# Placement of the scatter-window adds relative to the output-statistics chain on the Vector engine in the last edge iterations

A Trainium2 kernel in raw Bass, reviewed for correctness before it was run.

## The reference

~~~python
import numpy as np
import jax
import jax.numpy as jnp
def _softmax(x, axis=-1):
    return jax.nn.softmax(x, axis=axis)
def _gelu(x):
    return jax.nn.gelu(x, approximate=True)
def _silu(x):
    return jax.nn.silu(x)
def _sigmoid(x):
    return jax.nn.sigmoid(x)
def _layernorm(x, axis=-1, eps=1e-05):
    m = jnp.mean(x, axis=axis, keepdims=True)
    v = jnp.var(x, axis=axis, keepdims=True)
    return (x - m) / jnp.sqrt(v + eps)
def _scatter_add(tgt, idx, src, axis=0):
    return tgt.at[idx].add(src)
def _segment_sum(src, seg, n):
    return jax.ops.segment_sum(src, seg, n)
kernel_name = 'mk_gnn_preln_d1_gnn_r8_0c8c36'
def setup_inputs(seed: int=0):
    np.random.seed(seed)
    _w = jnp.asarray
    def _rec_inputs():
        import jax
        import jax.numpy as jnp
        _gk = jax.random.key(seed)
        x = -0.0005121 + 1.001 * jax.random.normal(jax.random.fold_in(_gk, 1), (12500, 64), jnp.float32)
        src = jax.random.randint(jax.random.fold_in(_gk, 2), (200000,), 0, 12500, jnp.int32)
        dst = jnp.minimum((12500 * jax.random.uniform(jax.random.fold_in(_gk, 3), (200000,)) ** 2.0).astype(jnp.int32), 99999)
        _o = jnp.argsort(dst, stable=True)
        src = src[_o]
        dst = dst[_o]
        edge_attr_64 = 0.000189758 + 1.00013 * jax.random.normal(jax.random.fold_in(_gk, 12), (200000, 64), jnp.float32)
        return (x, src, dst, edge_attr_64)
    x, src, dst, edge_attr_64 = _rec_inputs()
    def _L0_gnn_setup():
        import jax, jax.numpy as jnp
        import numpy as np
        N, E, H, G = (6250, 100000, 64, 256)
        HID = 64
        EPS = 1e-05
        def _mk_mlp(key, n_in, n_out, hid=HID):
            ks = jax.random.split(key, 8)
            def lin(k, i, o):
                s = 1.0 / np.sqrt(i)
                return (jax.random.uniform(k, (i, o), jnp.float32, -s, s), jnp.zeros((o,), jnp.float32))
            w0, b0 = lin(ks[0], n_in, hid)
            w1, b1 = lin(ks[1], hid, hid)
            w2, b2 = lin(ks[2], hid, hid)
            g = jnp.ones((hid,), jnp.float32)
            be = jnp.zeros((hid,), jnp.float32)
            wo, bo = lin(ks[3], hid, n_out)
            return (w0, b0, w1, b1, w2, b2, g, be, wo, bo)
        def _mlp(h, w0, b0, w1, b1, w2, b2, g, be, wo, bo):
            h = jax.nn.relu(h @ w0 + b0)
            h = jax.nn.relu(h @ w1 + b1)
            h = jax.nn.relu(h @ w2 + b2)
            mu = jnp.mean(h, axis=-1, keepdims=True)
            var = jnp.mean(jnp.square(h - mu), axis=-1, keepdims=True)
            h = (h - mu) / jnp.sqrt(var + EPS) * g + be
            return h @ wo + bo
        key = jax.random.key(seed)
        ks = jax.random.split(key, 8)
        d = {}
        d['x'] = jax.random.normal(ks[0], (N, H), jnp.float32)
        d['edge_index'] = jax.random.randint(ks[1], (2, E), 0, N, dtype=jnp.int32)
        d['edge_attr'] = jax.random.normal(ks[2], (E, H), jnp.float32)
        d['u'] = jax.random.normal(ks[3], (G, H), jnp.float32)
        d['batch'] = jnp.sort(jax.random.randint(ks[4], (N,), 0, G, dtype=jnp.int32))
        p1 = _mk_mlp(ks[5], 2 * H, H)
        p2 = _mk_mlp(ks[6], 3 * H, H)
        names1 = ['w1_0', 'b1_0', 'w1_1', 'b1_1', 'w1_2', 'b1_2', 'g1', 'be1', 'w1_o', 'b1_o']
        names2 = ['w2_0', 'b2_0', 'w2_1', 'b2_1', 'w2_2', 'b2_2', 'g2', 'be2', 'w2_o', 'b2_o']
        for n, v in zip(names1, p1):
            d[n] = v
        for n, v in zip(names2, p2):
            d[n] = v
        return d
    _L0_gnn_all = _L0_gnn_setup()
    _L0_gnn_in = {k: v for k, v in _L0_gnn_all.items() if k in ('u', 'w1_0', 'b1_0', 'w1_1', 'b1_1', 'w1_2', 'b1_2', 'g1', 'be1', 'w1_o', 'b1_o', 'w2_0', 'b2_0', 'w2_1', 'b2_1', 'w2_2', 'b2_2', 'g2', 'be2', 'w2_o', 'b2_o')}
    del _L0_gnn_all
    return {'x': x, 'src': src, 'dst': dst, 'edge_attr_64': edge_attr_64, 'L0_gnn_u': _L0_gnn_in['u'], 'L0_gnn_w1_0': _L0_gnn_in['w1_0'], 'L0_gnn_b1_0': _L0_gnn_in['b1_0'], 'L0_gnn_w1_1': _L0_gnn_in['w1_1'], 'L0_gnn_b1_1': _L0_gnn_in['b1_1'], 'L0_gnn_w1_2': _L0_gnn_in['w1_2'], 'L0_gnn_b1_2': _L0_gnn_in['b1_2'], 'L0_gnn_g1': _L0_gnn_in['g1'], 'L0_gnn_be1': _L0_gnn_in['be1'], 'L0_gnn_w1_o': _L0_gnn_in['w1_o'], 'L0_gnn_b1_o': _L0_gnn_in['b1_o'], 'L0_gnn_w2_0': _L0_gnn_in['w2_0'], 'L0_gnn_b2_0': _L0_gnn_in['b2_0'], 'L0_gnn_w2_1': _L0_gnn_in['w2_1'], 'L0_gnn_b2_1': _L0_gnn_in['b2_1'], 'L0_gnn_w2_2': _L0_gnn_in['w2_2'], 'L0_gnn_b2_2': _L0_gnn_in['b2_2'], 'L0_gnn_g2': _L0_gnn_in['g2'], 'L0_gnn_be2': _L0_gnn_in['be2'], 'L0_gnn_w2_o': _L0_gnn_in['w2_o'], 'L0_gnn_b2_o': _L0_gnn_in['b2_o']}
def reference(x, src, dst, edge_attr_64, L0_gnn_u, L0_gnn_w1_0, L0_gnn_b1_0, L0_gnn_w1_1, L0_gnn_b1_1, L0_gnn_w1_2, L0_gnn_b1_2, L0_gnn_g1, L0_gnn_be1, L0_gnn_w1_o, L0_gnn_b1_o, L0_gnn_w2_0, L0_gnn_b2_0, L0_gnn_w2_1, L0_gnn_b2_1, L0_gnn_w2_2, L0_gnn_b2_2, L0_gnn_g2, L0_gnn_be2, L0_gnn_w2_o, L0_gnn_b2_o):
    import jax
    import jax.numpy as jnp
    def _L0_gnn_ref(x, edge_index, edge_attr, u, batch, w1_0, b1_0, w1_1, b1_1, w1_2, b1_2, g1, be1, w1_o, b1_o, w2_0, b2_0, w2_1, b2_1, w2_2, b2_2, g2, be2, w2_o, b2_o):
        import jax, jax.numpy as jnp
        import numpy as np
        N, E, H, G = (6250, 100000, 64, 256)
        HID = 64
        EPS = 1e-05
        def _mk_mlp(key, n_in, n_out, hid=HID):
            ks = jax.random.split(key, 8)
            def lin(k, i, o):
                s = 1.0 / np.sqrt(i)
                return (jax.random.uniform(k, (i, o), jnp.float32, -s, s), jnp.zeros((o,), jnp.float32))
            w0, b0 = lin(ks[0], n_in, hid)
            w1, b1 = lin(ks[1], hid, hid)
            w2, b2 = lin(ks[2], hid, hid)
            g = jnp.ones((hid,), jnp.float32)
            be = jnp.zeros((hid,), jnp.float32)
            wo, bo = lin(ks[3], hid, n_out)
            return (w0, b0, w1, b1, w2, b2, g, be, wo, bo)
        def _mlp(h, w0, b0, w1, b1, w2, b2, g, be, wo, bo):
            h = jax.nn.relu(h @ w0 + b0)
            h = jax.nn.relu(h @ w1 + b1)
            h = jax.nn.relu(h @ w2 + b2)
            mu = jnp.mean(h, axis=-1, keepdims=True)
            var = jnp.mean(jnp.square(h - mu), axis=-1, keepdims=True)
            h = (h - mu) / jnp.sqrt(var + EPS) * g + be
            return h @ wo + bo
        row, col = (edge_index[0], edge_index[1])
        msg = jnp.concatenate([x[row], edge_attr], axis=1)
        msg = _mlp(msg, w1_0, b1_0, w1_1, b1_1, w1_2, b1_2, g1, be1, w1_o, b1_o)
        agg = jax.ops.segment_sum(msg, col, num_segments=x.shape[0])
        h = jnp.concatenate([x, agg, u[batch]], axis=1)
        return x + _mlp(h, w2_0, b2_0, w2_1, b2_1, w2_2, b2_2, g2, be2, w2_o, b2_o)
    edge_index = jnp.stack([src, dst])
    batch0 = jnp.zeros((12500,), jnp.int32)
    h = jnp.maximum(_layernorm(x, axis=-1), 0.0)
    x = x + _L0_gnn_ref(h, edge_index, edge_attr_64, L0_gnn_u, batch0, L0_gnn_w1_0, L0_gnn_b1_0, L0_gnn_w1_1, L0_gnn_b1_1, L0_gnn_w1_2, L0_gnn_b1_2, L0_gnn_g1, L0_gnn_be1, L0_gnn_w1_o, L0_gnn_b1_o, L0_gnn_w2_0, L0_gnn_b2_0, L0_gnn_w2_1, L0_gnn_b2_1, L0_gnn_w2_2, L0_gnn_b2_2, L0_gnn_g2, L0_gnn_be2, L0_gnn_w2_o, L0_gnn_b2_o)
    return x
_drawn_inputs = setup_inputs
def setup_inputs(seed=0):
    import zlib
    import numpy as np
    out = dict(_drawn_inputs(seed))
    spreads = {'L0_gnn_b1_0': (0.0, 0.1),
     'L0_gnn_b1_1': (0.0, 0.1),
     'L0_gnn_b1_2': (0.0, 0.1),
     'L0_gnn_g1': (1.0, 0.2),
     'L0_gnn_be1': (0.0, 0.1),
     'L0_gnn_b1_o': (0.0, 0.1),
     'L0_gnn_b2_0': (0.0, 0.367),
     'L0_gnn_b2_1': (0.0, 0.1),
     'L0_gnn_b2_2': (0.0, 0.1),
     'L0_gnn_g2': (1.0, 0.2),
     'L0_gnn_be2': (0.0, 0.1),
     'L0_gnn_b2_o': (0.0, 0.1)}
    factors = {}
    for name, (base, spread) in spreads.items():
        noise = np.random.default_rng([zlib.crc32(name.encode()), seed]).standard_normal(out[name].shape)
        drawn = base * np.exp(spread * noise) if base else spread * noise
        out[name] = jnp.asarray(drawn.astype(out[name].dtype))
    for name, factor in factors.items():
        out[name] = (out[name] * factor).astype(out[name].dtype)
    return out
~~~

## The kernel before

This version passed the check below.

Parts that the change does not touch are left out, as marked.

~~~python
import concourse.bass as bass
from concourse import mybir
from contextlib import ExitStack
def weight_columns():
    at, c = {}, 0
    for name, n in (("l0h", 128), ("l0e", 128), ("l1", 128), ("l2", 128), ("bias1", 3), ("n1", 128), ("n2", 128),
                    ("l0", 64), ("n0", 64), ("w1o", 64), ("w2a", 64), ("w2u", 64), ("w2o", 64), ("bias2", 3),
                    ("col", 6), ("bo", 64)):
        at[name] = (c, n)
        c += n
    return at, c
def gnn_layer(nc, x, src, dst, edge_attr, packed, out):
    f32, i32 = mybir.dt.float32, mybir.dt.int32
    ALU, ACT, AX = mybir.AluOpType, mybir.ActivationFunctionType, mybir.AxisListType
    P = 128
    N, H = x.shape
    E = src.shape[0]
    EPS = 1e-5
    TILES = 8
    HALF = TILES // 2
    GROUP = TILES * P
    CHUNK = 2 * P
    CPG = GROUP // CHUNK
    WIN = 64
    GROUPS = 2 * -(-E // (2 * GROUP))
    FULL = E // GROUP
    assert FULL == GROUPS - 1 and E % 2 == 0 and GROUPS >= 6
    CHUNKS = GROUPS * CPG
    CBLK = -(-CHUNKS // P)
    NODES = HALF * P
    NBLK = -(-N // NODES)
    LASTP = (N - (NBLK - 1) * NODES) // HALF
    assert (N - (NBLK - 1) * NODES) % HALF == 0 and NBLK > 1
    PAIRS = -(-NBLK // 2)
    NBE = 2 * PAIRS
    AGGW = NBE * NODES + WIN
    NPT = HALF // 2
    PARTS = 2 * NBE
    T0 = 4
    assert GROUPS > PARTS + 9
    PAD = -float(1 << 22)
    SLOW = 64
    assert E % SLOW == 0
    REALC = -(-E // CHUNK)
    TAILC = REALC - FULL * CPG
    TABK = -(-CBLK // 2)
    TABS = 2 * TABK
    NATS = sum(1 for n in (E // (P * CHUNK), E % (P * CHUNK) // CHUNK, E % CHUNK) if n)
    WC = 4
    XSTEP = -(-(NBLK - 1) // 6)
    XPIECES = [(b, min(b + XSTEP, NBLK - 1)) for b in range(0, NBLK - 1, XSTEP)]
    AT, COLS = weight_columns()
    ALLT = NPT + 2 * TILES
    NODE_T, RAW_T, OUT_T = 0, NPT, NPT + TILES
    ZSPLIT = AGGW * 2 // 5 // 64 * 64
    OUTS = [sum(16 * ((min(2 * q + 2, NBLK) - 2 * q > (2 * q + 2 >= NBLK)) + (2 * q + 2 >= NBLK))
                for q in range(PAIRS) if q % 2 == k) for k in range(2)]
    ctx = ExitStack()
    with ctx:
        def sb(name, shape, dt=f32):
            return ctx.enter_context(nc.sbuf_tensor(name, shape, dt))
        def sem(name):
            return ctx.enter_context(nc.semaphore(name))
# ... lines 64 to 113 left out
        def bank(name):
            return ctx.enter_context(nc.psum_tensor(name, [P, 512], f32))
        ps_ta, ps_tb, ps_l0, ps_l1, ps_l2, ps_agg = (bank(n) for n in ("ta", "tb", "l0", "l1", "l2", "agg"))
        ps_t2 = [bank("t2a"), bank("t2b")]
        AW = CPG * WIN
# ... lines 119 to 151 left out
        s_oh = sem("s_oh")
        s_agg = sem("s_agg")
        s_add = sem("s_add")
        s_dve = sem("s_dve")
# ... lines 156 to 177 left out
        def chunks_in(g):
            return TAILC if isinstance(g, int) and g == GROUPS - 1 else CPG
        def span(i):
            if not isinstance(i, int) or i >= T0:
                return NODE_T, ALLT
            return RAW_T, ALLT if i > 0 else OUT_T
# ... lines 184 to 203 left out
        def _(sp):
# ... lines 205 to 222 left out
            for g in range(2):
                sp.dma_start(rows[:, g, 1, :, :].rearrange("p (c t) d -> p c (t d)", t=2),
                             attr_rows(g * GROUP, CPG, P)).then_inc(s_attr[g], 16)
            sp.wait_ge(s_zero, 1)
            with nc.allow_non_contiguous_dma("one value of each chunk"):
                sp.dma_start(base_row[0:1, 0:REALC],
                             dst.rearrange("(o e) -> o e", o=1)[:, 0:(REALC - 1) * CHUNK + 1:CHUNK]).then_inc(s_base, 16)
            def load_attr(g, k):
                sp.wait_ge(s_trb, g - 1)
                sp.dma_start(rows[:, k, 1, :, :].rearrange("p (c t) d -> p c (t d)", t=2),
                             attr_rows(g * GROUP, CPG, P)).then_inc(s_attr[k], 16)
            def load_x(pieces):
                for b0, b1 in pieces:
# ... lines 236 to 281 left out
        def _(pool):
            pool.memset(nat[:, 0, CBLK - 1, :], 0).then_inc(s_natm, 1)
            pool.memset(nat[:, 1, CBLK - 1, :], int(PAD)).then_inc(s_natm, 1)
            pool.memset(ident[:, :], 0.0)
            pool.memset(drop63[:, :], 0.0)
# ... lines 287 to 337 left out
        def _(act):
            act.dma_start(w[:, :], packed).then_inc(s_w, 16)
            act.wait_ge(s_zero, 1)
            for c0 in range(ZSPLIT, AGGW, NODES):
                n = min(NODES, AGGW - c0)
                last = act.activation(node_in[0:H, c0:c0 + n], zeros[:, 0:n], ACT.Copy)
            last.then_inc(s_zeroa, 1)
            for n in range(TABS):
                k, q = divmod(n, TABK)
                act.wait_ge(s_tabp, n + 1)
                tab = (src_tab, dst_tab)[k]
                b0, b1 = 2 * q, min(2 * q + 2, CBLK)
                act.activation(tab[:, b0 * P:b1 * P, :].rearrange("p (b c) t -> p b t c", c=P),
                               ps_tab[n % 7][:, 0:(b1 - b0) * 2 * P].rearrange("p (b t c) -> p b t c", t=2, c=P),
                               ACT.Copy).then_inc(s_tabc, 1)
            def edge_iter(i, k, opens, mid, late, nodes, after):
                if mid:
                    act.wait_ge(s_l2, i)
                    c = chunks_in(i - 1) * P
                    act.activation(h2[:, 0:c], ps_l2[:, 0:c], ACT.Relu, bias=bias1[:, 2:3]).then_inc(s_h2, 1)
                n = chunks_in(i) * P
                if opens:
                    act.wait_ge(s_tra, i + 1)
                    act.activation(xT[:, 0:n], ps_ta[:, 0:n], ACT.Copy).then_inc(s_xa, 1)
                if late:
                    act.wait_ge(s_rd, i - 1)
                    for q in range(2 * chunks_in(i - 2)):
                        last = act.activation(cen[:, k, q, 0:H - 1], ps_t2[k][:, q * H:(q + 1) * H - 1], ACT.Identity,
                                              scale=rstd[:, 1 - k, OUT_T + q:OUT_T + q + 1], bias=shift[:, 1 - k, q:q + 1])
                    last.then_inc(s_cen, 1)
                if opens:
                    act.wait_ge(s_l0, i + 1)
                    act.activation(h0[:, 0:n], ps_l0[:, 0:n], ACT.Relu, bias=bias1[:, 0:1]).then_inc(s_h0, 1)
                if opens or mid:
                    act.wait_ge(s_var, i + 2)
                    root_step(P, *span(i)).then_inc(s_root, 1)
                if after:
                    act.wait_ge(s_trb, i + 2)
                    c = chunks_in(i + 1) * P
                    act.activation(xT[:, GROUP // 2:GROUP // 2 + c], ps_tb[:, 0:c], ACT.Copy).then_inc(s_xb, 1)
                if nodes is not None:
                    act.wait_ge(s_hT, i - T0)
                    act.activation(node_in[H:P, bass.ds(nodes * NODES, NODES)]
                                   .rearrange("d (p t) -> d t p", t=HALF)[:, (1 - k) * NPT:(2 - k) * NPT, :],
                                   ps_agg[H:P, 0:NPT * P].rearrange("d (t p) -> d t p", p=P), ACT.Copy).then_inc(s_hTc, 1)
                if opens:
                    act.wait_ge(s_l1, i + 1)
                    act.activation(h1[:, 0:n], ps_l1[:, 0:n], ACT.Relu, bias=bias1[:, 1:2]).then_inc(s_h1, 1)
            act.wait_ge(s_w, 16)
            act.wait_ge(s_var, 1)
            root_step(P, RAW_T, OUT_T).then_inc(s_root, 1)
            act.wait_ge(s_trb, 1)
            act.activation(xT[:, GROUP // 2:GROUP], ps_tb[:, :], ACT.Copy).then_inc(s_xb, 1)
            edge_iter(0, 0, True, False, 0, None, True)
            edge_iter(1, 1, True, True, 0, None, True)
            for i in (2, 3, 4):
                edge_iter(i, i % 2, True, True, 1, None, True)
            with act.Fori(2, PARTS // 2 + 2) as n:
                edge_iter(n * 2 + 1, 1, True, True, 1, n - 2, True)
                edge_iter(n * 2 + 2, 0, True, True, 1, n - 2, True)
            act.wait_ge(s_flagp, 1)
            act.activation(flag[0:1, 0:1], ps_agg[H:H + 1, 0:1], ACT.Copy).then_inc(s_flag, 1)
            with act.Fori(PARTS // 2 + 2, GROUPS // 2 - 2) as n:
                edge_iter(n * 2 + 1, 1, True, True, 1, None, True)
                edge_iter(n * 2 + 2, 0, True, True, 1, None, True)
            act.wait_ge(s_flag, 1)
            f = act.value_load(flag[0:1, 0:1], min_val=0, max_val=P)
            edge_iter(GROUPS - 3, 1, True, True, 1, None, True)
            edge_iter(GROUPS - 2, 0, True, True, 1, None, True)
            edge_iter(GROUPS - 1, 1, True, True, 1, None, False)
            edge_iter(GROUPS, 0, False, True, 1, None, False)
            edge_iter(GROUPS + 1, 1, False, False, 1, None, False)
            with act.If(f > 0):
                with act.Fori(1, E // SLOW + 1) as v:
                    act.wait_ge(s_fvar, v * 2 - 1)
                    root_step(SLOW, 0, 1).then_inc(s_froot, 1)
                    act.wait_ge(s_fT, v)
                    act.activation(xT[:, 0:SLOW], ps_ta[:, 0:SLOW], ACT.Copy).then_inc(s_fx, 1)
                    for k, (ps, h) in enumerate(((ps_l0, h0), (ps_l1, h1), (ps_l2, h2))):
                        act.wait_ge(s_fl[k], v)
                        act.activation(h[0:H, 0:SLOW], ps[0:H, 0:SLOW], ACT.Relu, bias=bias1[0:H, k:k + 1]).then_inc(s_fh[k], 1)
                    act.wait_ge(s_fvar, v * 2)
                    root_step(SLOW, 0, 1).then_inc(s_froot, 1)
            act.wait_ge(s_wc, WC)
            for q in range(PAIRS + 1):
                if q < PAIRS:
                    act.wait_ge(s_n0, q + 1)
                    if q:
                        act.wait_ge(s_n1, q)
                    act.activation(h0[:, :], ps_l0[:, :], ACT.Relu, bias=bias2[:, 0:1]).then_inc(s_nh0, 1)
                if q > 1:
                    act.wait_ge(s_nvar, q - 1)
                    root_step(P, 0, TILES).then_inc(s_nroot, 1)
                if q:
                    act.wait_ge(s_n2, q)
                    if q > 1:
                        act.wait_ge(s_no, q - 1)
                    act.activation(h2[:, :], ps_l2[:, :], ACT.Relu, bias=bias2[:, 2:3]).then_inc(s_nh2, 1)
                if q < PAIRS:
                    act.wait_ge(s_n1, q + 1)
                    if q:
                        act.wait_ge(s_n2, q)
                    act.activation(h1[:, :], ps_l1[:, :], ACT.Relu, bias=bias2[:, 1:2]).then_inc(s_nh1, 1)
            act.wait_ge(s_nvar, PAIRS)
            root_step(P, 0, TILES).then_inc(s_nroot, 1)
        @block.vector
        def _(dve):
            dve.memset(zeros[:, :], 0.0)
            dve.memset(base_row[:, :], 0).then_inc(s_zero, 1)
            dve.memset(xn[:, (NBLK - 1) * HALF:NBE * HALF, :], 0.0).then_inc(s_zero, 1)
            dve.memset(node_in[0:H, 0:ZSPLIT], 0.0)
            dve.memset(wno[:, :], 0.0)
            dve.memset(cen[:, :, :, H - 1], 1.0).then_inc(s_zero, 1)
            chain = [0]
            def link(ins):
                chain[0] += 1
                ins.then_inc(s_dve, 1)
                dve.wait_ge(s_dve, chain[0])
            dve.wait_ge(s_nats, 16 * NATS)
            nc.vector.tensor_copy(natf[:, 0, :, :], nat[:, 0, :, :]).then_inc(s_natf, 1)
            dve.wait_ge(s_natd, 16 * NATS)
            link(nc.vector.tensor_copy(natf[:, 1, :, :], nat[:, 1, :, :]))
            link(nc.vector.tensor_scalar(base_f[:, :], natf[:, 1, :, 0], 0.0, None, ALU.max))
            nc.vector.tensor_tensor(natf[:, 1, :, :], natf[:, 1, :, :],
                                    base_f[:, :].unsqueeze(2).to_broadcast([P, CBLK, CHUNK]),
                                    ALU.subtract).then_inc(s_natf, 1)
            dve.wait_ge(s_w, 16)
            dve.wait_ge(s_const, 1)
            link(nc.vector.tensor_scalar(lnw[:, 0, :], drop63[:, :], col[:, 0:1], None, ALU.mult))
            nc.vector.tensor_copy(lnw[:, 0, H - 1:H], col[:, 1:2]).then_inc(s_wc, 1)
            dve.wait_ge(s_wp, 1)
            link(nc.vector.tensor_copy(lnw[:, 1, :], ps_agg[0:H, 0:H]))
            nc.vector.tensor_tensor(lnw[:, 1, H - 1:H], lnw[:, 1, H - 1:H], col[:, 2:3], ALU.add).then_inc(s_wc, 1)
            dve.wait_ge(s_wp, 2)
            nc.vector.tensor_copy(wn0[0:H, :], ps_agg[0:H, 64:64 + H])
            nc.vector.tensor_tensor(bias2[0:H, 0:1], bias2[0:H, 0:1], ps_agg[0:H, 128:129], ALU.add)
            nc.vector.tensor_tensor(bias2[H:P, 0:1], bias2[H:P, 0:1], ps_agg[H:P, 128:129], ALU.add)
            link(nc.vector.tensor_tensor(bo_row[:, :], bo_row[:, :], ps_agg[0:1, 256:256 + H], ALU.add))
            nc.vector.tensor_scalar(w2o_s[:, :], w2o_s[:, :], col[:, 4:5], None, ALU.mult).then_inc(s_wc, 1)
            dve.wait_ge(s_wp, 3)
            nc.vector.tensor_copy(wno[0:H, 0:H], ps_agg[0:H, 320:320 + H])
            nc.vector.tensor_copy(wno[H:P, H:P], ps_agg[H:P, 320:320 + H])
            nc.vector.tensor_copy(bo_all[:, :], ps_agg[:, 384:384 + H]).then_inc(s_wc, 1)
            base_regs = [dve.alloc_register(f"window_base{c}") for c in range(CPG)]
            def edge_iter(i, k, gathered, stage, mid, agg, nodes):
                j = 1 - k
                lo, hi = span(i)
                raws, outs = 2 * chunks_in(i + 1), 2 * chunks_in(i - 1)
                if agg:
                    a = i - 2
                    dve.reg_load(base_regs, base_row[0:1, bass.ds(a * CPG, CPG)])
                    bases = [dve.snap(reg, min_val=0, max_val=N - 1) for reg in base_regs]
                def add_window(c):
                    if agg and c < chunks_in(i - 2):
                        if agg > 1 or c:
                            dve.wait_ge(s_add, a * CPG + c)
                        win = node_in[0:H, bass.ds(bases[c], WIN)]
                        nc.vector.tensor_tensor(win, win, ps_agg[0:H, k * AW + c * WIN:k * AW + (c + 1) * WIN],
                                                ALU.add).then_inc(s_add, 1)
                base = i * 8 + 8
                if gathered is not None:
                    dve.wait_ge(s_gath[j], gathered)
                    for q in range(raws):
                        last = nc.vector.bn_stats(bn[:, RAW_T + q, :], raw[:, j, q, :])
                if nodes is not None:
                    xb = xn[:, bass.ds(nodes * NPT, NPT), :]
                    for q in range(NPT):
                        last = nc.vector.bn_stats(bn[:, NODE_T + q, :], xb[:, q, :])
                if mid:
                    dve.wait_ge(s_t2, i)
                    ps = ps_t2[j][:, :].rearrange("p (q d) -> p q d", d=H)
                    for q in range(outs):
                        last = nc.vector.bn_stats(bn[:, OUT_T + q, :], ps[:, q, :])
                stats = gathered is not None or mid
                b, s = bn[:, lo:hi, :], st[:, :, lo:hi]
                if stats:
                    last.then_inc(s_st, 1)
                if mid:
                    nc.vector.tensor_tensor(
                        onehot[:, j, 0:outs, :], iota[:, :].unsqueeze(1).to_broadcast([P, outs, WIN]),
                        dst_tab[:, bass.ds(i * CPG - CPG, chunks_in(i - 1)), :].rearrange("p c t -> p (c t)").unsqueeze(2)
                        .to_broadcast([P, outs, WIN]), ALU.is_equal).then_inc(s_oh, 1)
                if stats:
                    dve.wait_ge(s_st, base + 1)
                    nc.vector.tensor_tensor(s[:, 0, :], b[:, :, 1], b[:, :, 4], ALU.subtract).then_inc(s_st, 1)
                    nc.vector.tensor_tensor(s[:, 3, :], b[:, :, 2], b[:, :, 5], ALU.add)
                    dve.wait_ge(s_st, base + 2)
                    nc.vector.scalar_tensor_tensor(s[:, 1, :], s[:, 0, :], -0.5, b[:, :, 1], ALU.mult, ALU.add)
                    nc.vector.scalar_tensor_tensor(s[:, 2, :], s[:, 0, :], 0.25, s[:, 0, :], ALU.mult, ALU.mult).then_inc(s_st, 1)
                if stage:
                    nc.vector.tensor_copy(idx[:, j, :], src_tab[:, bass.ds(i * CPG + 3 * CPG, CPG), :]
                                          .rearrange("p c t -> p (c t)"))
                if stats:
                    dve.wait_ge(s_st, base + 3)
                    var_step(P, lo, hi).then_inc(s_var, 1)
                if gathered is not None:
                    nc.vector.tensor_tensor(rows[:, j, 0, 0:raws, :], raw[:, j, 0:raws, :],
                                            st[:, 1, RAW_T:RAW_T + raws].unsqueeze(2).to_broadcast([P, raws, H]),
                                            ALU.subtract).then_inc(s_free[j], 1)
                if nodes is not None:
                    nc.vector.tensor_tensor(hs[:, k, :, :], xb, st[:, 1, NODE_T:RAW_T].unsqueeze(2)
                                            .to_broadcast([P, NPT, H]), ALU.subtract)
                if agg:
                    dve.wait_ge(s_agg, i - 1)
                if stats:
                    dve.wait_ge(s_root, i + 2)
                    nc.vector.reciprocal(s[:, 5, :], s[:, 5, :]).then_inc(s_st, 1)
                    add_window(0)
                    dve.wait_ge(s_st, base + 4)
                    nc.vector.tensor_tensor(s[:, 6, :], s[:, 5, :], s[:, 5, :], ALU.mult).then_inc(s_st, 1)
                    add_window(1)
                    dve.wait_ge(s_st, base + 5)
                    nc.vector.scalar_tensor_tensor(s[:, 6, :], s[:, 4, :], EPS, s[:, 6, :], ALU.add, ALU.mult).then_inc(s_st, 1)
                    add_window(2)
                    dve.wait_ge(s_st, base + 6)
                    nc.vector.tensor_scalar(s[:, 6, :], s[:, 6, :], -0.5, 1.5, ALU.mult, ALU.add).then_inc(s_st, 1)
                    add_window(3)
                    dve.wait_ge(s_st, base + 7)
                    nc.vector.tensor_tensor(rstd[:, k, lo:hi], s[:, 5, :], s[:, 6, :], ALU.mult).then_inc(s_st, 1)
                    dve.wait_ge(s_st, base + 8)
                else:
                    for c in range(CPG):
                        add_window(c)
                if mid:
                    nc.vector.scalar_tensor_tensor(shift[:, k, :], st[:, 1, OUT_T:ALLT], -1.0, rstd[:, k, OUT_T:ALLT],
                                                   ALU.mult, ALU.mult).then_inc(s_rd, 1)
                if gathered is not None:
                    nc.vector.scalar_tensor_tensor(rows[:, j, 0, 0:raws, :], rows[:, j, 0, 0:raws, :], 0.0,
                                                   rstd[:, k, RAW_T:RAW_T + raws].unsqueeze(2).to_broadcast([P, raws, H]),
                                                   ALU.max, ALU.mult).then_inc(s_norm, 1)
                if nodes is not None:
                    nc.vector.scalar_tensor_tensor(hs[:, k, :, :], hs[:, k, :, :], 0.0,
                                                   rstd[:, k, NODE_T:RAW_T].unsqueeze(2).to_broadcast([P, NPT, H]),
                                                   ALU.max, ALU.mult).then_inc(s_ln, 1)
                    dve.wait_ge(s_ln, i + 1 - T0)
                    nc.vector.tensor_tensor(xb, xb, hs[:, k, :, :], ALU.add).then_inc(s_xs, 1)
            GV = 16 * TILES
            dve.wait_ge(s_tabc, TABK)
            edge_iter(-1, 1, GV, True, False, 0, None)
            edge_iter(0, 0, GV, True, False, 0, None)
            dve.wait_ge(s_natf, 2)
            d = natf[:, 1, :, :].rearrange("p b e -> p (b e)")
            real = nat[:, 1, :, :].rearrange("p b e -> p (b e)").bitcast(f32)
            link(nc.vector.tensor_reduce(bad[:, 0:1], d, AX.X, ALU.max))
            edge_iter(1, 1, 2 * GV, True, True, 0, None)
            link(nc.vector.scalar_tensor_tensor(real, d, PAD / 2, d, ALU.is_gt, ALU.mult))
            dve.wait_ge(s_zero, 3)
            dve.wait_ge(s_zeroa, 1)
            dve.wait_ge(s_base, 16)
            edge_iter(2, 0, 2 * GV, True, True, 1, None)
            link(nc.vector.tensor_reduce(bad[:, 1:2], real, AX.X, ALU.min))
            link(nc.vector.tensor_scalar(bad[:, 2:3], bad[:, 0:1], float(WIN - 1), None, ALU.is_gt))
            nc.vector.scalar_tensor_tensor(bad[:, 2:3], bad[:, 1:2], 0.0, bad[:, 2:3],
                                           ALU.is_lt, ALU.max).then_inc(s_bad, 1)
            edge_iter(3, 1, 3 * GV, True, True, 2, None)
            dve.wait_ge(s_x, 16 * (len(XPIECES) + 1))
            with dve.Fori(2, PARTS // 2 + 2) as n:
                edge_iter(n * 2, 0, n * GV + GV, True, True, 2, n * 2 - 4)
                edge_iter(n * 2 + 1, 1, n * GV + 2 * GV, True, True, 2, n * 2 - 3)
            with dve.Fori(PARTS // 2 + 2, GROUPS // 2 - 2) as n:
                edge_iter(n * 2, 0, n * GV + GV, True, True, 2, None)
                edge_iter(n * 2 + 1, 1, n * GV + 2 * GV, True, True, 2, None)
            n = GROUPS // 2
            dve.wait_ge(s_flag, 1)
            f = dve.value_load(flag[0:1, 0:1], min_val=0, max_val=P)
            edge_iter(GROUPS - 4, 0, (n - 1) * GV, True, True, 2, None)
            edge_iter(GROUPS - 3, 1, n * GV, False, True, 2, None)
            edge_iter(GROUPS - 2, 0, (n - 1) * GV + 32 * TAILC, False, True, 2, None)
            edge_iter(GROUPS - 1, 1, None, False, True, 2, None)
            edge_iter(GROUPS, 0, None, False, True, 2, None)
            edge_iter(GROUPS + 1, 1, None, False, False, 2, None)
            dve.wait_ge(s_add, REALC)
            with dve.If(f > 0):
                dve.memset(node_in[0:H, :], 0.0).then_inc(s_fz, 1)
                dve.wait_ge(s_fz, 1)
                dve.sem_inc(s_fd, 1)
                dve.sem_inc(s_fadd, 1)
                with dve.Fori(1, E // SLOW + 1) as v:
                    step = [0]
                    def link(ins):
                        step[0] += 1
                        ins.then_inc(s_fs, 1)
                        dve.wait_ge(s_fs, v * 16 - 16 + step[0])
                    dve.wait_ge(s_fg, v * 16)
                    link(nc.vector.bn_stats(bn[0:SLOW, 0, :], slow_raw[:, :]))
                    mean_steps(link, SLOW, 0, 1)
                    nc.vector.tensor_scalar(slow_rows[:, 0, :], slow_raw[:, :], st[0:SLOW, 1, 0:1], None, ALU.subtract)
                    var_step(SLOW, 0, 1).then_inc(s_fvar, 1)
                    dve.wait_ge(s_froot, v * 2 - 1)
                    rstd_steps(link, SLOW, 0, 1, 0)
                    nc.vector.tensor_scalar(slow_rows[:, 0, :], slow_rows[:, 0, :], 0.0, rstd[0:SLOW, 0, 0:1],
                                            ALU.max, ALU.mult).then_inc(s_frow, 1)
                    dve.wait_ge(s_fU, v)
                    link(nc.vector.bn_stats(bn[0:SLOW, 0, :], ps_t2[0][0:SLOW, 0:H]))
                    mean_steps(link, SLOW, 0, 1)
                    nc.vector.tensor_scalar(slow_cen[:, :], ps_t2[0][0:SLOW, 0:H], st[0:SLOW, 1, 0:1], None, ALU.subtract)
                    var_step(SLOW, 0, 1).then_inc(s_fvar, 1)
                    dve.wait_ge(s_froot, v * 2)
                    rstd_steps(link, SLOW, 0, 1, 0)
                    nc.vector.scalar_tensor_tensor(slow_cen[:, H - 1:H], st[0:SLOW, 4, 0:1], EPS,
                                                   rstd[0:SLOW, 0, 0:1], ALU.add, ALU.mult)
                    nc.vector.tensor_scalar(slow_diag[:, :], ident[0:SLOW, 0:SLOW], rstd[0:SLOW, 0, 0:1],
                                            None, ALU.mult).then_inc(s_frd, 1)
                    dve.wait_ge(s_fm, v)
                    nc.vector.tensor_copy(slow_msg[:, :], ps_tb[0:H, 0:SLOW]).then_inc(s_fc, 1)
                    dve.wait_ge(s_fz, 1)
                    dve.wait_ge(s_fc, v)
                    with dve.Fori(0, SLOW) as e:
                        node = dve.value_load(slow_dst[0:1, bass.ds(e, 1)], min_val=0, max_val=N - 1)
                        dve.wait_ge(s_fadd, v * SLOW + e - (SLOW - 1))
                        c = node_in[0:H, bass.ds(node, 1)]
                        nc.vector.tensor_tensor(c, c, slow_msg[:, bass.ds(e, 1)], ALU.add).then_inc(s_fadd, 1)
                    dve.wait_ge(s_fadd, v * SLOW + 1)
                    dve.sem_inc(s_fd, 1)
            dve.sem_inc(s_sums, 1)
            for q in range(PAIRS):
                step = [0]
                def link(ins):
                    step[0] += 1
                    ins.then_inc(s_nst, 1)
                    dve.wait_ge(s_nst, q * 8 + step[0])
                dve.wait_ge(s_nt, q + 1)
                ps = ps_t2[0][:, :].rearrange("p (k h d) -> p (k h) d", h=2, d=H)
                for t in range(TILES):
                    last = nc.vector.bn_stats(bn[:, t, :], ps[:, t, :])
                link(last)
                mean_steps(link, P, 0, TILES)
                var_step(P, 0, TILES).then_inc(s_nvar, 1)
                dve.wait_ge(s_nroot, q + 1)
                rstd_steps(link, P, 0, TILES, q % 2)
                dve.wait_ge(s_no, q + 1)
                if q >= 2:
                    dve.wait_ge(s_out[q % 2], 16 * (q // 2))
                po = (ps_ta, ps_tb)[q % 2][:, :].rearrange("p (t h d) -> p t h d", h=2, d=H)
                nc.vector.tensor_tensor(res[:, q % 2, :, :].rearrange("p (h t) d -> p t h d", h=2), po,
                                        rstd[:, q % 2, 0:TILES].rearrange("p (t h) -> p t h", h=2).unsqueeze(3)
                                        .to_broadcast([P, HALF, 2, H]), ALU.mult).then_inc(s_nscaled, 1)
        @block.tensor
        def _(pe):
            pe.wait_ge(s_const, 1)
            for n in range(TABS):
                k, q = divmod(n, TABK)
                if q == 0:
                    pe.wait_ge(s_natf, k + 1)
                if n >= 7:
                    pe.wait_ge(s_tabc, n - 6)
                for b in range(2 * q, min(2 * q + 2, CBLK)):
                    for t in range(2):
                        o = (b - 2 * q) * 2 * P + t * P
                        last = pe.transpose(ps_tab[n % 7][:, o:o + P],
                                            natf[:, k, b, :].rearrange("c (p t) -> c t p", t=2)[:, t, :], ident[:, :])
                last.then_inc(s_tabp, 1)
            pe.wait_ge(s_w, 16)
            pe.wait_ge(s_wc, 1)
            pe.matmul(ps_agg[0:H, 0:H], w1o_s[:, :], lnw[:, 0, :], start=True, stop=True).then_inc(s_wp, 1)
            pe.wait_ge(s_wc, 2)
            pe.matmul(ps_agg[0:H, 64:64 + H], lnw[:, 1, :], w2a_s[:, :], start=True, stop=True)
            pe.matmul(ps_agg[0:H, 128:129], w2u_s[:, :], col[:, 3:4], start=True, stop=True)
            pe.matmul(ps_agg[H:P, 128:129], w2u_s[:, :], col[:, 3:4], start=True, stop=True)
            pe.matmul(ps_agg[0:1, 256:256 + H], col[:, 5:6], w2o_s[:, :], start=True, stop=True).then_inc(s_wp, 1)
            pe.wait_ge(s_wc, 3)
            pe.matmul(ps_agg[0:H, 320:320 + H], lnw[:, 2, :], w2o_s[:, :], start=True, stop=True)
            pe.matmul(ps_agg[H:P, 320:320 + H], lnw[:, 2, :], w2o_s[:, :], start=True, stop=True)
            pe.matmul(ps_agg[:, 384:384 + H], one_row[:, :], bo_row[:, :], start=True, stop=True).then_inc(s_wp, 1)
            pe.wait_ge(s_wc, WC)
            pe.wait_ge(s_tabc, TABS)
            def attrs_turned(g, k, attrs):
                pe.wait_ge(s_attr[k], attrs)
                for c in range(chunks_in(g)):
                    last = pe.transpose(ps_tb[:, c * P:(c + 1) * P],
                                        rows[:, k, 1, 2 * c:2 * c + 2, :].rearrange("p t d -> p (t d)"), ident[:, :])
                last.then_inc(s_trb, 1)
            def edge_iter(i, k, opens, mid, agg, attrs, nodes):
                if mid:
                    pe.wait_ge(s_h1, i)
                    m = chunks_in(i - 1) * P
                    pe.matmul(ps_l2[:, 0:m], wl2[:, :], h1[:, 0:m], start=True, stop=True).then_inc(s_l2, 1)
                n = chunks_in(i) * P
                if opens:
                    pe.wait_ge(s_norm, i + 1)
                    for c in range(chunks_in(i)):
                        last = pe.transpose(ps_ta[:, c * P:(c + 1) * P],
                                            rows[:, k, 0, 2 * c:2 * c + 2, :].rearrange("p t d -> p (t d)"), ident[:, :])
                    last.then_inc(s_tra, 1)
                if mid:
                    pe.wait_ge(s_h2, i)
                    for t in range(chunks_in(i - 1)):
                        last = pe.transpose(ps_t2[1 - k][:, t * P:(t + 1) * P], h2[:, t * P:(t + 1) * P], ident[:, :])
                    last.then_inc(s_t2, 1)
                if opens:
                    pe.wait_ge(s_xb, i + 1)
                    pe.matmul(ps_l0[:, 0:n], wl0e[:, :], xT[:, GROUP // 2:GROUP // 2 + n], start=True, stop=False)
                    pe.wait_ge(s_xa, i + 1)
                    pe.matmul(ps_l0[:, 0:n], wl0h[:, :], xT[:, 0:n], start=False, stop=True).then_inc(s_l0, 1)
                if attrs is not None:
                    attrs_turned(i + 1, 1 - k, attrs)
                if agg:
                    pe.wait_ge(s_cen, i - 1)
                    pe.wait_ge(s_oh, i - 1)
                    for c in range(chunks_in(i - 2)):
                        for t in range(2):
                            o = k * AW + c * WIN
                            last = pe.matmul(ps_agg[0:H, o:o + WIN], cen[:, k, 2 * c + t, :],
                                             onehot[:, k, 2 * c + t, :], start=(t == 0), stop=(t == 1))
                    last.then_inc(s_agg, 1)
                if nodes:
                    pe.wait_ge(s_ln, i - T0)
                    for t in range(NPT):
                        last = pe.matmul(ps_agg[H:P, t * P:(t + 1) * P], hs[:, 1 - k, t, :], ident[:, :],
                                         start=True, stop=True)
                    last.then_inc(s_hT, 1)
                if opens:
                    pe.wait_ge(s_h0, i + 1)
                    pe.matmul(ps_l1[:, 0:n], wl1[:, :], h0[:, 0:n], start=True, stop=True).then_inc(s_l1, 1)
            attrs_turned(0, 0, 16)
            edge_iter(0, 0, True, False, False, 16, False)
            edge_iter(1, 1, True, True, False, 32, False)
            for i in (2, 3, 4):
                edge_iter(i, i % 2, True, True, True, 16 * ((i + 1) // 2 + 1), False)
            with pe.Fori(2, PARTS // 2 + 2) as n:
                edge_iter(n * 2 + 1, 1, True, True, True, n * 16 + 32, True)
                edge_iter(n * 2 + 2, 0, True, True, True, n * 16 + 32, True)
            pe.wait_ge(s_bad, 1)
            pe.wait_ge(s_hTc, PARTS)
            pe.matmul(ps_agg[H:H + 1, 0:1], bad[:, 2:3], ones[:, :], start=True, stop=True).then_inc(s_flagp, 1)
            with pe.Fori(PARTS // 2 + 2, GROUPS // 2 - 2) as n:
                edge_iter(n * 2 + 1, 1, True, True, True, n * 16 + 32, False)
# ... lines 765 to 852 left out
def kernel(**inputs):
# ... lines 854 to 861 left out
    for name, a in given.items():
        a = _np.ascontiguousarray(a)
        arrays[f"in_{name}_dram"] = a
        args.append(nc.dram_tensor(f"in_{name}_dram", a.shape, _mybir.dt.from_np(a.dtype), kind="ExternalInput").ap())
    shape = tuple(inputs['x'].shape)
    out = nc.dram_tensor("out_0_dram", shape, _mybir.dt.float32, kind="ExternalOutput").ap()
# ... lines 868 to 871 left out
~~~

## The change

In most edge iterations the Vector engine hides the latency of its reciprocal-square-root chain by putting the four window adds of an earlier group between the steps. In iteration `GROUPS` the pipeline is draining, and the next stage on the Scalar engine waits only for `rstd` and `shift`. The change computes those first, raises `s_rd`, and then adds the four windows, so that centring and the last aggregation can start sooner while the Vector engine finishes its adds. All other iterations keep their order.

~~~diff
--- before.py
+++ after.py
@@ -536,23 +536,28 @@
                                             ALU.subtract).then_inc(s_free[j], 1)
                 if nodes is not None:
                     nc.vector.tensor_tensor(hs[:, k, :, :], xb, st[:, 1, NODE_T:RAW_T].unsqueeze(2)
                                             .to_broadcast([P, NPT, H]), ALU.subtract)
-                if agg:
+                between = not (isinstance(i, int) and i == GROUPS)
+                if agg and between:
                     dve.wait_ge(s_agg, i - 1)
                 if stats:
                     dve.wait_ge(s_root, i + 2)
                     nc.vector.reciprocal(s[:, 5, :], s[:, 5, :]).then_inc(s_st, 1)
-                    add_window(0)
+                    if between:
+                        add_window(0)
                     dve.wait_ge(s_st, base + 4)
                     nc.vector.tensor_tensor(s[:, 6, :], s[:, 5, :], s[:, 5, :], ALU.mult).then_inc(s_st, 1)
-                    add_window(1)
+                    if between:
+                        add_window(1)
                     dve.wait_ge(s_st, base + 5)
                     nc.vector.scalar_tensor_tensor(s[:, 6, :], s[:, 4, :], EPS, s[:, 6, :], ALU.add, ALU.mult).then_inc(s_st, 1)
-                    add_window(2)
+                    if between:
+                        add_window(2)
                     dve.wait_ge(s_st, base + 6)
                     nc.vector.tensor_scalar(s[:, 6, :], s[:, 6, :], -0.5, 1.5, ALU.mult, ALU.add).then_inc(s_st, 1)
-                    add_window(3)
+                    if between:
+                        add_window(3)
                     dve.wait_ge(s_st, base + 7)
                     nc.vector.tensor_tensor(rstd[:, k, lo:hi], s[:, 5, :], s[:, 6, :], ALU.mult).then_inc(s_st, 1)
                     dve.wait_ge(s_st, base + 8)
                 else:
@@ -560,8 +565,12 @@
                         add_window(c)
                 if mid:
                     nc.vector.scalar_tensor_tensor(shift[:, k, :], st[:, 1, OUT_T:ALLT], -1.0, rstd[:, k, OUT_T:ALLT],
                                                    ALU.mult, ALU.mult).then_inc(s_rd, 1)
+                if not between:
+                    dve.wait_ge(s_agg, i - 1)
+                    for c in range(CPG):
+                        add_window(c)
                 if gathered is not None:
                     nc.vector.scalar_tensor_tensor(rows[:, j, 0, 0:raws, :], rows[:, j, 0, 0:raws, :], 0.0,
                                                    rstd[:, k, RAW_T:RAW_T + raws].unsqueeze(2).to_broadcast([P, raws, H]),
                                                    ALU.max, ALU.mult).then_inc(s_norm, 1)
~~~

## The check

The check is the build for the chip, then a run in the instruction-level simulator with its race detector on. The run must end, and the outputs must be finite and agree with the reference within bounds. The ways it can end:

A. it passes
B. a data race: two accesses to the same memory (SBUF, PSUM or DRAM) that nothing orders, a PSUM bank conflict among them
C. a semaphore race: a wait that different increments can meet, or an increment or clear that is not ordered with a wait and can change what the wait sees
D. deadlock or hang: instructions wait on each other for ever, whether the build finds the cycle, the simulator stops, or the run times out
E. NaN or inf turns up in an output or on the way
F. wrong values: finite, but they differ from the reference by more than the check allows
G. a read of memory that was never written or still holds another tile's data, or an access out of bounds
H. the build refuses the kernel: no space, an operand or instruction that the hardware rules do not allow, or a check of the builder such as low-precision accumulation
I. the chip stops the program with an error

## The review, before the run

Sizes: E = 200000 and GROUP = 1024 give GROUPS = 196, FULL = 195, REALC = 782 and TAILC = 2. `between` is false only for the Python integer i = 196. Loop iterations and the other peeled ones emit the same instructions as before.

**Counts.**
- `s_st` still gets eight increments in iteration 196, in the same order, so the waits `base + 1` to `base + 8` hold.
- `s_add`: iteration 196 has a = 194. It waits for 776 to 779 and adds four windows. Iteration 197 waits for 780 and 781 and adds two, reaching 782 = REALC. Safe.
- `s_rd` still reaches 196, only earlier.
- `between` is true at 197, so it still waits for `s_agg` and takes the `else` branch. No window is added twice or dropped.

**Deadlock.** The moved `dve.wait_ge(s_agg, i - 1)` waits for 195, raised by TensorE's aggregation in iteration 196. That needs `s_cen` and `s_oh` at 195, both fed by Vector iteration 195. No cycle.

**Registers.** The `bases` snaps are taken at the top of the iteration. The next `reg_load` comes later on the same engine. Safe.

**`cen` reuse.** ScalarE's iteration 197 overwrites `cen[:, 1]`, last read by TensorE's aggregation in iteration 195. Vector iteration 195 waited for `s_agg` >= 194, which covers that read, before `s_rd` reached 195. Safe.

**`onehot`.** It is written before the moved block, and its ordering is unchanged. Safe.

**`node_in`.** The adds stay chained by `s_add`, and the consumers follow `dve.wait_ge(s_add, REALC)`. Safe.

**`ps_agg`.** This is one 512-column fp32 bank, split into halves by `k * AW` with AW = 256. Aggregation writes partitions 0:64 of one half, and Vector reads partitions 0:64 of a half. The halves are disjoint in columns, but they share the bank and quadrants 0 and 1. The Trainium skill's page on PSUM says two engines touching one bank and quadrant at once collide even at disjoint columns, so each aggregation must follow the previous iteration's window reads.

No wait on `s_add` is visible in TensorE's `edge_iter`. Its `if agg:` block waits only for `s_cen` and `s_oh`. The old ordering went round:
- window adds of Vector iteration i-1, then `shift` raising `s_rd` to i-1;
- ScalarE `act.wait_ge(s_rd, i - 1)`, then `s_cen`;
- TensorE `pe.wait_ge(s_cen, i - 1)`, then aggregation i.

`s_rd` thus doubled as the release of the bank, because the adds stood before it in Vector's order.

The change breaks that link at i = 196. Vector raises `s_rd` to 196 and only then reads columns 0:256 of `ps_agg[0:H]`. ScalarE's iteration 197 needs just `s_rd` >= 196 and runs four activations, since `2 * chunks_in(195)` = 4. It raises `s_cen` to 196, and TensorE's iteration 197 then writes columns 256:384 of the same bank and partitions. Its other wait, `s_oh` >= 196, is met early in Vector iteration 196. Nothing orders this write against the four reads.

The times are close as well: four short activations and a matmul start against four serially chained PSUM adds, roughly a microsecond each way. A real overlap is plausible, and a detector that works by ordering needs none.

The node matmuls and their copies use partitions 64:128, which are other quadrants, and end long before.

**Numerics and values.** Operands and add order are the same, and the columns are disjoint. Without a race report the sums would be right.

The least trusted place is the `if not between:` block after the `s_rd` increment. The remaining doubts are that TensorE's omitted tail calls hold an extra wait, or that disjoint columns are not treated as a conflict.

Chances: A 15%, B 79%, C 1%, D 1%, E 0.5%, F 1.5%, G 0.5%, H 0.5%, I 1%.

Forecast: B

## The result

The version failed with a data race.

~~~text
PsumBankConflict: PSUM bank conflict (core 0): PE WRITE(agg) and the earlier DVE READ(agg) both use PSUM bank 5, partitions 0-31, and nothing orders them: the earlier instruction is DVE instruction #7151 and engine PE is only synchronized with DVE instructions through #7149. Two engines may not access one 2048-byte PSUM bank within the same 32-partition quadrant at the same time, reads included and whether or not their bytes overlap (here partitions 0-63 on DVE and 0-63 on PE): the bank is one single-ported RAM per partition and the hardware does not arbitrate. On trn2 the NEFF runs to completion and NRT reports TRAINIUM_NC_ERROR_TYPE_PSUM_COLLISION (NRT_EXEC_COMPLETED_WITH_ERR, code 1004), a colliding read can return corrupted data and a colliding Activation or DVE write is mostly dropped; measured for every pairing of a PE write, an Activation read or write and a DVE read or write in one block, clean across quadrants and across banks. Order the two with a semaphore wait, or put them on different banks. (neuron-cc's scheduler fences such pairs, in a pass concourse does not run; Tile serializes the accesses to each PSUM bank.)
Prior Instruction I-2188 : DVE TensorTensor out=[dt.float32@node_in_set:R[DVE_tmp_2191][[13376, 64], [1, 64]]] in=[dt.float32@node_in_set:R[DVE_tmp_2191][[13376, 64], [1, 64]], dt.float32@agg_set+64:[[512, 64], [1, 64]]] op=AluOpType.add  update:S[s_add]++1
Current Instruction I-3263 :  PE Matmult wait:S[s_oh]>=196 out=[dt.float32@agg_set+256:[[512, 64], [1, 64]]] in=[dt.float32@onehot_set+512:[[1024, 128], [1, 64]], dt.float32@cen_set+512:[[1024, 128], [1, 64]]] start_tensor_calc=True stop_tensor_calc=False tile_size=(128, 64) tile_position=(0, 0) 
~~~

## The repair

A later version passed the same check. Against the failing version:

~~~diff
--- before.py
+++ after.py
@@ -737,18 +737,20 @@
                     pe.wait_ge(s_xb, i + 1)
                     pe.matmul(ps_l0[:, 0:n], wl0e[:, :], xT[:, GROUP // 2:GROUP // 2 + n], start=True, stop=False)
                     pe.wait_ge(s_xa, i + 1)
                     pe.matmul(ps_l0[:, 0:n], wl0h[:, :], xT[:, 0:n], start=False, stop=True).then_inc(s_l0, 1)
                 if attrs is not None:
                     attrs_turned(i + 1, 1 - k, attrs)
                 if agg:
                     pe.wait_ge(s_cen, i - 1)
                     pe.wait_ge(s_oh, i - 1)
+                    if not opens and not mid:
+                        pe.wait_ge(s_add, FULL * CPG)
                     for c in range(chunks_in(i - 2)):
                         for t in range(2):
                             o = k * AW + c * WIN
                             last = pe.matmul(ps_agg[0:H, o:o + WIN], cen[:, k, 2 * c + t, :],
                                              onehot[:, k, 2 * c + t, :], start=(t == 0), stop=(t == 1))
                     last.then_inc(s_agg, 1)
                 if nodes:
                     pe.wait_ge(s_ln, i - T0)
                     for t in range(NPT):
~~~

## Why

The shape numbers are GROUPS = 196, FULL = 195, CPG = 4, TAILC = 2 and REALC = 782. `between` is false only for the Python integer i = 196, so only that Vector iteration changed order.

**The two accesses**
- The PE instruction writes `agg_set+256` and waits for `S[s_oh]>=196`. In `edge_iter`, `pe.wait_ge(s_oh, i - 1)` gives i = 197. Offset 256 is `k * AW` with k = 1 and c = 0, and `start_tensor_calc=True` marks t = 0. It is the first aggregation matmul of iteration 197.
- The DVE instruction adds into `node_in` from `agg_set+64`. That is k = 0 and c = 1, the second window add. With s_oh at 196 on the other side, it belongs to iteration 196, where `edge_iter(GROUPS, 0, ...)` has k = 0.
- `ps_agg` is one bank of 512 fp32 columns. The two halves share no column, but both accesses use partitions 0-63. The message counts that as a conflict whether or not bytes overlap.

**The lost order.** TensorE's `edge_iter` in the failing version waits for `s_cen` and `s_oh` before aggregating, and for nothing raised by the adds. Before the change the path was indirect:
1. The Vector engine issued the four adds of iteration 196, then the `shift` instruction that raises `s_rd` to 196.
2. ScalarE's iteration 197 waited with `act.wait_ge(s_rd, i - 1)` and raised `s_cen` to 196.
3. TensorE's iteration 197 waited for that value and wrote the bank.

The `if not between:` block puts the adds after the `s_rd` increment, so step 1 no longer covers them. `s_oh` does not help, because the one-hot compare comes earlier still in the same Vector iteration. The tool's numbers agree: PE is synchronized through DVE instruction #7149 and the read is #7151. If the numbering skips waits, #7149 is the `shift` instruction, #7150 the add for c = 0 and #7151 the add for c = 1. That numbering is an inference.

**The repair.** Inside `if agg:` it adds

`if not opens and not mid:` / `pe.wait_ge(s_add, FULL * CPG)`

The value is 195 × 4 = 780. Iteration 196 has a = 194 and takes `s_add` from 776 to 780, so the wait is met only after its last add. The condition selects iteration 197, the only one that neither opens a group nor has a middle stage in the ScalarE calls printed; TensorE's own tail calls are left out of the listing. The other lines of the hunk are context.

This is a cure, since the matmul now really follows the reads. It cannot deadlock. The adds of iteration 196 need `s_agg` at 195, which TensorE raised in its iteration 196, earlier in its own order. The increments beyond 780 come from Vector iteration 197, which waits for the `s_agg` that this aggregation raises. The early `s_rd` stays, so centring may still overlap the adds; the wait holds the aggregation matmuls and whatever TensorE has after them.

**Not settled.** The message names one pair. By the code the other three adds of iteration 196 were unordered too, but no run lists them. Nor does it show whether the two accesses overlapped in simulated time, or whether the reordering saved any.

## On a chip

It can do harm: the Trainium skill's page on PSUM and the tool message both say that a TensorE write and a VectorE read in one bank and quadrant at once raise `PSUM_COLLISION` (status 1004), and that colliding reads may return wrong data even at disjoint columns. Those sums would then go into `node_in`. Whether the two would meet on a given run depends on timing that nothing here measures.

## The review in hindsight

The review was right. The deciding step was to treat the halves of `ps_agg` as one resource and ask what held TensorE back from it: "`s_rd` thus doubled as the release of the bank, because the adds stood before it in Vector's order." Following `s_rd` to `s_cen` to the aggregation at i = 197 then named the two sets of accesses that contain the tool's pair, with the correct columns 256:384 against 0:256.

One small flaw: "roughly a microsecond each way" is an estimate given without its working, and no run printed here measures it. The forecast did not need it, as the review said itself.

## What to carry to other kernels

When work is moved to the far side of a semaphore increment, list everything that increment stood for, including later engines that reach it through a chain of other semaphores. A signal named for one result may also be the only release of a buffer or bank that another engine writes next. In PSUM, make that list by bank and 32-partition quadrant: halves split by columns still need an order between two engines. If the early signal is wanted, give the next writer its own wait on the moved work's counter, as the repair does with `s_add`.
